# A change to a kernel

A Trainium2 kernel in raw Bass. Each change is traced through the code before it is run; then its result is given, and at the end why.

## The inputs

From the reference program:

~~~python
kernel_name = 'mk_flamingo_gated_d4_seqx_r4_c39a11'
~~~

The reference program's inputs, by name, type and shape:

~~~text
x: float32 [2, 1024, 256]
ctx_1024: float32 [2, 77, 256]
g_xattn: float32 [4]
g_ffn: float32 [4]
L0_ffn_w_gate: float32 [704, 256]
L0_ffn_w_up: float32 [704, 256]
L0_ffn_w_down: float32 [256, 704]
L1_xattn_Wq: float32 [256, 256]
L1_xattn_bq: float32 [256]
L1_xattn_Wk: float32 [256, 256]
L1_xattn_bk: float32 [256]
L1_xattn_Wv: float32 [256, 256]
L1_xattn_bv: float32 [256]
L1_xattn_We: float32 [256, 256]
L1_xattn_be: float32 [256]
L1_ffn_W1: float32 [256, 1024]
L1_ffn_b1: float32 [1024]
L1_ffn_W2: float32 [1024, 256]
L1_ffn_b2: float32 [256]
L2_xattn_ln_gamma: float32 [256]
L2_xattn_ln_beta: float32 [256]
L2_xattn_w_q: float32 [256, 1024]
L2_xattn_w_kv: float32 [256, 2048]
L2_xattn_w_out: float32 [1024, 256]
L2_xattn_b_out: float32 [256]
L2_xattn_gate: float32 [1]
L2_ffn_kernel: float32 [256, 256]
L2_ffn_bias: float32 [256]
L2_ffn_a: float32 [256, 16]
L2_ffn_b: float32 [16, 256]
L3_xattn_Wq: float32 [256, 256]
L3_xattn_bq: float32 [256]
L3_xattn_Wk: float32 [256, 256]
L3_xattn_bk: float32 [256]
L3_xattn_Wv: float32 [256, 256]
L3_xattn_bv: float32 [256]
L3_xattn_Wo: float32 [256, 256]
L3_xattn_bo: float32 [256]
L3_ffn_gate_w: float32 [16, 256]
L3_ffn_w_gate: float32 [16, 256, 128]
L3_ffn_w_up: float32 [16, 256, 128]
L3_ffn_w_down: float32 [16, 128, 256]
L3_ffn_sw_gate: float32 [256, 128]
L3_ffn_sw_up: float32 [256, 128]
L3_ffn_sw_down: float32 [128, 256]
~~~

## The kernel

This version passes the check below. Parts that the changes do not touch are left out, as marked.

~~~python
from contextlib import ExitStack
import concourse.bass as bass
from concourse import mybir
from concourse.alu_op_type import AluOpType as ALU
F32 = mybir.dt.float32
F32R = mybir.dt.float32r
BF16 = mybir.dt.bfloat16
I32 = mybir.dt.int32
ACT = mybir.ActivationFunctionType
AX_X = mybir.AxisListType.X
AX_XY = mybir.AxisListType.XY
RMAX = bass.bass_isa.ReduceOp.max
P = 128
D = 256
KD = D // P
B, S = 2, 1024
T = B * S // P
TB = T // B
SK = 77
H = 16
HK = H * SK
KT = -(-HK // P)
# ... lines 23 to 35 left out
SCORE_BANKS = [(0, 6), (6, 12), (12, 16)]
PT_CHUNKS = [(0, 4), (4, 8), (8, 10)]
# ... lines 38 to 59 left out
def has(t):
    return not isinstance(t, int) or 0 <= t < T
# ... lines 62 to 73 left out
def flamingo(nc, x_in, ctx_t, ctx_r, gates, tables, attn_in, bias_rows, fp4_in, ffn1_in, ffn2_in, moe_in,
             v_pairs, out):
    with ExitStack() as stack:
# ... lines 77 to 173 left out
        bank = [enter(nc.psum_tensor(f"bank{n}", [P, 512], F32)) for n in range(8)]
# ... lines 175 to 192 left out
        def link(dve, instruction):
            instruction.then_inc(chain, 1)
            dve.wait_ge(chain, chain_n.up())
# ... lines 196 to 199 left out
        FRONT = ("stat_ready", "rstd_ready", "xn_ready", "tr_filled", "tr_copied")
# ... lines 201 to 204 left out
        a_s = {l: stage_sems(f"att{l}", *FRONT, "s_ready", "s_read", "exp_done", "o_ready", "on_ready", "y_ready",
# ... lines 206 to 226 left out
        def ln_apply(dve, t, slot, s, dst):
            wait(dve, s["rstd_ready"], t + 1)
            return dve.tensor_scalar(dst, xt(t), mv[:, slot, 0:1], rstd[:, slot:slot + 1], ALU.subtract,
                                     ALU.mult)
        def transposes(pe, s, tr, blocks, banks):
            wait(pe, s["tr_copied"], tr.n - 1)
# ... lines 233 to 240 left out
        def take(act, s, tr, dst, rows, cols, banks, shape=None):
# ... lines 242 to 245 left out
            act.copy(dst, src).then_inc(s["tr_copied"], 1)
# ... lines 247 to 250 left out
        prob = [carve(work, at, (KT * P,)) for _ in range(2)]
# ... lines 252 to 290 left out
        OUT_BANKS = {1: [(0, 16)], 2: SCORE_BANKS, 3: [(0, 16)]}
# ... lines 292 to 328 left out
        before, total = {}, 0
        for part, l in (("kv", 3), ("bias", 3), ("kv", 2), ("bias", 2), ("kv", 1), ("bias", 1)):
# ... lines 331 to 398 left out
        def setup_vector(dve, part, l):
# ... lines 400 to 402 left out
            if part == "kv":
# ... lines 404 to 406 left out
                for t in range(nt):
# ... lines 408 to 416 left out
                    for bb in range(B):
                        kb = dve.tensor_tensor(
                            b["KB"][:, bb, t * hpt * SK:(t + 1) * hpt * SK].rearrange("p (h k) -> p h k", h=hpt),
                            b["kT"][:, t:t + 1, bb * SK:(bb + 1) * SK].to_broadcast([P, hpt, SK]),
                            hmask[e][:, :, None].to_broadcast([P, hpt, SK]), ALU.mult)
# ... lines 422 to 427 left out
                dve.tensor_copy(b["qbB"], b["qb"][:, :, None].to_broadcast([P, nt, 96])).then_inc(s["kb_ready"], 1)
# ... lines 429 to 439 left out
            if part == "bias":
                hi = hi_before[l]
                for t in range(nt):
                    for c0, c1 in head_chunks(hpt):
# ... lines 444 to 449 left out
                        dve.scalar_tensor_tensor(r, by_batch(bank[(nd - 1) % 4][0:64, 0:n * B * SK]),
                                                 float(e) ** -0.5, mid, ALU.mult,
                                                 ALU.subtract).then_inc(s["dve_read"], 1)
                        dve.wait_ge(s["dve_read"], nd)
                        link(dve, dve.tensor_copy(mid, r))
                        link(dve, dve.tensor_tensor(low, r[0:32], low, ALU.subtract))
        def crow_view(l, a, z, h0, n):
            return crow[l][a:z].rearrange("p (b x) -> p b x", b=B)[:, :, h0 * SK:(h0 + n) * SK]
# ... lines 458 to 488 left out
        def setup_pool(pool, l):
# ... lines 490 to 492 left out
            for bb in range(B):
                for j in range(3):
                    pool.tensor_tensor(vb[:, bb, :, j, 0:e], b["vp"][:, bb * KT:(bb + 1) * KT, :],
                                       pmask[:, :, j:j + 1].to_broadcast([P, KT, e]), ALU.mult)
# ... lines 497 to 522 left out
        def fp4_scale(dve, src, sc, inv, apply=True):
            link(dve, dve.tensor_reduce(sc, src.rearrange("p (a b) -> p a b", b=QB), AX_X, ALU.max,
                                        apply_absolute_value=True))
            link(dve, dve.tensor_scalar(sc, sc, 1.0 / 6.0, 1e-12, ALU.mult, ALU.max))
            link(dve, dve.reciprocal(inv, sc))
        def fp4_steps(dve, y, m, inv):
            link(dve, dve.scalar_tensor_tensor(
                y.rearrange("p (a b) -> p a b", b=QB), y.rearrange("p (a b) -> p a b", b=QB), NUDGE,
                inv[:, :, None].to_broadcast([y.shape[0], inv.shape[1], QB]), ALU.mult, ALU.mult))
# ... lines 532 to 554 left out
        def quantise_vector(dve, pieces):
            s = q_s
            for n in pieces:
# ... lines 558 to 569 left out
                sc, inv, m = wsc[n % 2][0:rows, 0:nb], winv[0:rows, 0:nb], wm[n % 2][0:rows, 0:cols]
                fp4_scale(dve, y, sc, inv)
# ... lines 572 to 575 left out
                else:
                    link(dve, ins)
                    link(dve, dve.tensor_tensor(y, y, m, ALU.add))
                    link(dve, dve.tensor_tensor(y, y, m, ALU.subtract))
                    y3 = y.rearrange("p (a b) -> p a b", b=QB)
                    dve.tensor_tensor(y3, y3, sc[:, :, None].to_broadcast([rows, nb, QB]),
                                      ALU.mult).then_inc(s["vector_ready"], 1)
                    dve.wait_ge(s["vector_ready"], n // 2 + 1)
        def misc_vector(dve):
# ... lines 585 to 589 left out
            link(dve, dve.tensor_reduce(small[0:NE, 8:9], wgs, AX_X, ALU.add))
            dve.tensor_scalar(small[0:NE, 9:10], small[0:NE, 8:9], 1e-24, None, ALU.max).then_inc(s["misc"], 1)
            dve.wait_ge(s["bias_hi"], 1)
            link(dve, dve.tensor_tensor(brest, braw[0:64], brow[0:64, :], ALU.subtract))
            link(dve, dve.tensor_copy(brow[0:64, :], brest))
            dve.tensor_tensor(brow[0:32, :], brest[0:32], brow[0:32, :], ALU.subtract)
# ... lines 596 to 601 left out
            link(dve, dve.tensor_scalar(w, w, MAGIC_INT, None, ALU.subtract))
# ... lines 603 to 610 left out
        def misc_pool(pool):
            s = q_s
            pc = 1
            for n in POOL_PIECES:
                y, rows, cols = fp4_piece(n)
                nb = cols // QB
                sc, m = wsc[n % 2][0:rows, 0:nb], wm[n % 2][0:rows, 0:cols]
                pool.wait_ge(s["m_ready"], n // 2 + 1)
                for op in (ALU.add, ALU.subtract):
# ... lines 620 to 623 left out
                pool.tensor_tensor(y3, y3, sc[:, :, None].to_broadcast([rows, nb, QB]),
# ... lines 625 to 631 left out
        def quantised_tensor(pe, part):
            s, na = q_s, before[part]
            def unit(blocks):
# ... lines 635 to 639 left out
            if part == "gate_up":
                for piece in range(4):
                    pe.wait_ge(s["pool_ready" if piece in POOL_PIECES else "vector_ready"], piece // 2 + 1)
                    y = fp4_piece(piece)[0]
                    for k in range(KD):
                        unit([(y[:, r * D + k * P:r * D + (k + 1) * P], r * FR) for r in range(4)])
                        na += 1
            if part == "down":
                pe.wait_ge(s["pool_ready"], 3)
                pe.wait_ge(s["vector_ready"], 3)
                for kt in range(0, FP // P, 2):
                    unit([(raw_d[:, rt, (kt + j) * P:(kt + j + 1) * P], j * D + rt * P)
                          for j in range(2) for rt in range(2)])
                    na += 1
            if part == "gate_w":
                pe.wait_ge(s["gw"], 1)
                unit([(wgs[:, k * P:(k + 1) * P], k * NE) for k in range(KD)])
# ... lines 657 to 664 left out
        def quantised_scalar(act, part):
            na = before[part]
            def unit(dst, cols, parts=None):
# ... lines 668 to 672 left out
            if part == "gate_up":
                for piece in range(4):
                    mat, half = piece // 2, piece % 2
                    for k in range(KD):
                        c = mat * FI + half * 4 * FR
                        unit(wguT[:, k, c:c + 4 * FR], 4 * FR)
                        na += 1
            if part == "down":
                for kt in range(0, FP // P, 2):
                    unit(wdT[:, kt:kt + 2, :], 2 * D, 2)
                    na += 1
            if part == "gate_w":
                unit(gwT[:], KD * NE, KD)
# ... lines 686 to 700 left out
        def split_pool(pool, l, n):
# ... lines 702 to 704 left out
            pool.tensor_tensor(lo, raw, hi.bitcast(F32), ALU.subtract).then_inc(w_lo_done, 1)
        TR34 = (3, 4)
        def att0_tensor(pe):
            s, tr = a_s[0], Count()
            def step(t, p):
                if has(t):
                    pe.wait_ge(s["tr_copied"], tr.n)
# ... lines 712 to 715 left out
                    last.then_inc(s["s_ready"], 1)
                if has(t - 1):
                    pe.wait_ge(s["exp_done"], t)
                    transposes(pe, s, tr, [(prob[1 - p][:, 0:SK], SK)], TR34)
# ... lines 720 to 723 left out
                if has(t - 1):
                    pe.wait_ge(s["tr_copied"], pt_unit)
# ... lines 726 to 731 left out
        def att0_scalar(act):
            s, tr = a_s[0], Count()
            def step(t, p):
# ... lines 735 to 738 left out
                if has(t):
                    act.wait_ge(s["s_read"], t + 1)
                    act.activation(prob[p][:, 0:SK], bank[p][:, 0:SK], ACT.Exp,
# ... lines 742 to 744 left out
        def att0_vector(dve):
            s = a_s[0]
            def step(t, p):
                if has(t):
                    dve.wait_ge(s["s_ready"], t + 1)
                    dve.tensor_reduce(small[:, p:p + 1], bank[p][:, 0:SK], AX_X, ALU.max,
                                      negate=True).then_inc(s["s_read"], 1)
# ... lines 752 to 771 left out
                first = 2
                for t in range(4):
                    ln_root(pool, t, t % 2, s)
                    if t:
                        split_pool(pool, "vw", t - 1)
                split_pool(pool, "vw", 3)
            with pool.Fori(first, T // 2) as i:
                for p in range(2):
                    ln_root(pool, 2 * i + p, p, s)
                if split:
                    for p in range(2):
                        split_pool(pool, l, 2 * i + p - 2)
            for n in range(T - 2, {1: T, 3: NE + 1}[l]) if split else ():
                split_pool(pool, l, n)
            end_stage(pool, "pool")
        def att_tensor(pe, l):
            s, tr = a_s[l], Count()
            e = WIDTH[l]
            nt = H * e // P
            ob = OUT_BANKS[l]
            no = len(ob)
            ot_units = max(1, nt // 4)
            v_cols = KT * 3 * (e + 1)
            row = {1: 0, 2: 2, 3: 4}[l]
            def step(t, p):
                if has(t):
                    pe.wait_ge(s["tr_copied"], tr.n)
                    for j, (h0, h1) in enumerate(SCORE_BANKS):
                        wait(pe, s["s_read"], 3 * t - 2 + j)
                        n, col = (h1 - h0) * SK, (t // TB) * HK + h0 * SK
                        dst = bank[j][:, 0:n]
                        for k in range(KD):
                            pe.matmul(dst, xnT[p][:, k, :], A[l][:, k, bass.ds(col, n)], start=k == 0, stop=False)
                        pe.matmul(dst, ones3[:], crow[l][:, bass.ds(col, n)], start=False,
                                  stop=True).then_inc(s["s_ready"], 1)
                if has(t - 2):
                    for u in range(ot_units):
                        n = min(4, nt)
                        pe.wait_ge(s["on_ready"], no * (t - 2) + (1 if no == 1 else 2 + u))
                        transposes(pe, s, tr, [(onorm[:, k * P:(k + 1) * P], P) for k in range(n * u, n * u + n)],
                                   TR34)
                    ot_unit = tr.n
                units = []
                if has(t - 1):
                    pe.wait_ge(s["exp_done"], t)
                    for c0, c1 in PT_CHUNKS:
                        transposes(pe, s, tr, [(prob[1 - p][:, k * P:(k + 1) * P], P) for k in range(c0, c1)], TR34)
                        units.append(tr.n)
                        if len(units) == 2:
                            if has(t - 2):
                                project(t, ot_unit)
                            values(t, 0, units, p)
                elif has(t - 2):
                    project(t, ot_unit)
                if has(t + 1):
                    pe.wait_ge(s["xn_ready"], t + 2)
                    transposes(pe, s, tr, [(xn[1 - p][:, k * P:(k + 1) * P], P) for k in range(KD)], TR34)
                if has(t - 1):
                    values(t, 1, units, p)
            def project(t, ot_unit):
                pe.wait_ge(s["tr_copied"], ot_unit)
                wait(pe, s["y_read"], t - 2)
                for k in range(nt):
                    pe.matmul(bank[7][:, 0:D], onormT[:, k, :], Wo[l][:, k, :], start=k == 0, stop=False)
                pe.matmul(bank[7][:, 0:D], ones3[:], brow[:, row * D:(row + 1) * D], start=False,
                          stop=True).then_inc(s["y_ready"], 1)
            def values(t, part, units, p):
                v0 = ((t - 1) // TB) * v_cols
                work_list = []
                for g, (h0, h1) in enumerate(ob):
                    for k in range(KT):
                        a, z = tile_heads(k)
                        a2, z2 = max(a, h0), min(z, h1 - 1)
                        if a2 <= z2:
                            work_list.append((g, k, a2, z2, a))
                first_half = [w for w in work_list if w[1] < 4 and (no == 1 or w[0] == 0)]
                items = first_half if part == 0 else [w for w in work_list if w not in first_half]
                for g, k, a, z, a0 in items:
                    mine = [w for w in work_list if w[0] == g]
                    h0 = ob[g][0]
# ... lines 852 to 858 stand in the diff
                                     Vb[l][:, bass.ds(v0 + (k * 3 + a - a0) * (e + 1), (z - a + 1) * (e + 1))],
                                     start=mine[0][1] == k, stop=mine[-1][1] == k, skip_group_check=True)
                    if mine[-1][1] == k:
                        last.then_inc(s["o_ready"], 1)
            pipeline(pe, -1, step, [(tr, 2 * (4 + ot_units))], T + 1)
            end_stage(pe, "pe")
        def att_scalar(act, l):
            s, tr = a_s[l], Count()
            nt = H * WIDTH[l] // P
            ot_units = max(1, nt // 4)
            def step(t, p):
                if has(t - 2):
                    for u in range(ot_units):
                        n = min(4, nt)
                        take(act, s, tr, onormT[:, n * u:n * u + n, :], P, n * P, TR34, n)
                if has(t - 1):
                    for c0, c1 in PT_CHUNKS:
                        take(act, s, tr, probT[:, c0:c1, :], P, (c1 - c0) * P, TR34, c1 - c0)
                if has(t + 1):
                    take(act, s, tr, xnT[1 - p], P, D, TR34, KD)
                if has(t):
                    act.wait_ge(s["s_read"], 3 * t + 3)
                    act.activation(prob[p][:, 0:HK], prob[p][:, 0:HK], ACT.Exp).then_inc(s["exp_done"], 1)
                    if l in w_hi_done:
                        split_scalar(act, l, t)
            if l in w_hi_done:
                act.wait_ge(*{1: (ld["w1"], 32), 3: (ld["moe"], 16)}[l])
            pipeline(act, -1, step, [(tr, 2 * (4 + ot_units))], T + 1)
            if l == 3:
                split_scalar(act, l, NE)
            end_stage(act, "act")
        def att_vector(dve, l):
            s = a_s[l]
            e = WIDTH[l]
            ob = OUT_BANKS[l]
            no = len(ob)
            gate = {1: tg[:, 1:2], 2: tg2[:], 3: tg[:, 3:4]}[l]
            mx = small[:, 32:48]
            rs = small[:, 48:64]
            def step(t, p):
                if has(t):
                    for j, (h0, h1) in enumerate(SCORE_BANKS):
                        n = h1 - h0
                        sc = bank[j][:, 0:n * SK].rearrange("p (h k) -> p h k", h=n)
                        dve.wait_ge(s["s_ready"], 3 * t + j + 1)
                        link(dve, dve.tensor_reduce(mx[:, h0:h1], sc, AX_X, ALU.max))
                        dve.tensor_tensor(prob[p][:, h0 * SK:h1 * SK].rearrange("p (h k) -> p h k", h=n), sc,
                                          mx[:, h0:h1, None].to_broadcast([P, n, SK]),
                                          ALU.subtract).then_inc(s["s_read"], 1)
                if has(t + 1):
                    ln_apply(dve, t + 1, 1 - p, s, xn[1 - p]).then_inc(s["xn_ready"], 1)
                if has(t + 2):
                    ln_stats(dve, t + 2, p, s, twice=l == 2)
                if has(t - 2):
                    dve.wait_ge(s["y_ready"], t - 1)
                    dve.scalar_tensor_tensor(xt(t - 2), bank[7][:, 0:D], gate, xt(t - 2), ALU.mult,
                                             ALU.add).then_inc(s["y_read"], 1)
                if has(t - 1):
                    for g, (h0, h1) in enumerate(ob):
                        n = h1 - h0
                        o = bank[5 + (g + 1 - p) % 2][:, 0:n * (e + 1)].rearrange("p (h e) -> p h e", h=n)
                        dve.wait_ge(s["o_ready"], no * (t - 1) + g + 1)
                        link(dve, dve.reciprocal(rs[:, h0:h1], o[:, :, e]))
                        dve.tensor_tensor(onorm[:, h0 * e:h1 * e].rearrange("p (h e) -> p h e", h=n), o[:, :, 0:e],
                                          rs[:, h0:h1, None].to_broadcast([P, n, e]),
                                          ALU.mult).then_inc(s["on_ready"], 1)
            pipeline(dve, -2, step, [(chain_n, 2 * (3 + 2 + no))], T + 1)
            end_stage(dve, "dve")
        def three(a, b):
            return (a[0], b[0]), (a[0], b[1]), (a[1], b[0])
        V_ITEMS = [(g, k, max(tile_heads(k)[0], h0), min(tile_heads(k)[1], h1 - 1))
                   for g, (h0, h1) in enumerate(SCORE_BANKS) for k in range(KT)
                   if max(tile_heads(k)[0], h0) <= min(tile_heads(k)[1], h1 - 1)]
        def att2_tensor(pe):
            s, tr = a_s[2], Count()
            no = len(SCORE_BANKS)
            def scores(t, p, j):
                h0, h1 = SCORE_BANKS[j]
                wait(pe, s["s_read"], 3 * t - 2 + j)
                n, col = (h1 - h0) * SK, (t // TB) * HK + h0 * SK
                dst = bank[j][:, 0:n]
                for i, (x_, a) in enumerate(three((xT_hi[p], xT_lo[p]), (a2_hi, a2_lo))):
                    for k in range(KD):
                        pe.matmul(dst, x_[:, k, :], a[:, bass.ds(col + k * B * HK, n)],
                                  start=i == 0 and k == 0, stop=False)
                pe.matmul(dst, ones3[:], crow[2][:, bass.ds(col, n)], start=False, stop=True).then_inc(s["s_ready"], 1)
            def project(t, unit):
                pe.wait_ge(s["tr_copied"], unit)
                wait(pe, s["y_read"], t - 2)
                for k in range(8):
                    for i, (o, w) in enumerate(three((onT_hi, onT_lo), (vw_hi, vw_lo))):
                        pe.matmul(bank[7][:, 0:D], o[:, k, :], w[:, VC + k * D:VC + (k + 1) * D],
                                  start=k == 0 and i == 0, stop=False)
                pe.matmul(bank[7][:, 0:D], ones3[:], brow[:, 2 * D:3 * D], start=False,
                          stop=True).then_inc(s["y_ready"], 1)
            def values(t, p, part, units):
                v0 = ((t - 1) // TB) * KT * 3 * VW[2]
                first = [w for w in V_ITEMS if w[0] == 0 and w[1] < 4]
                for g, k, a, z in first if part == 0 else [w for w in V_ITEMS if w not in first]:
                    mine = [w[1] for w in V_ITEMS if w[0] == g]
# ... lines 959 to 965 stand in the diff
                                         v[:, bass.ds(v0 + (k * 3 + a - a0) * VW[2], (z - a + 1) * VW[2])],
                                         start=k == mine[0] and i == 0, stop=k == mine[-1] and i == 2,
                                         skip_group_check=True)
# ... lines 969 to 975 stand in the diff
                        transposes(pe, s, tr, [(onorm[:, k * P:(k + 1) * P], P) for k in range(4 * u, 4 * u + 4)], TR34)
# ... lines 977 to 986 stand in the diff
                        transposes(pe, s, tr, [(prob[1 - p][:, k * P:(k + 1) * P], P) for k in range(*PT_CHUNKS[j])],
                                   TR34)
                        units.append(tr.n)
                if has(t - 1) and isinstance(t, int) and t == 1:
                    pe.wait_ge(w_lo_done, T + T + 4)
                if has(t - 2):
                    project(t, on_unit)
                if has(t - 1):
                    values(t, p, 0, units)
                if has(t + 1):
                    pe.wait_ge(s["xn_ready"], t + 2)
                    transposes(pe, s, tr, [(xn[1 - p][:, k * P:(k + 1) * P], P) for k in range(KD)], TR34)
                if has(t - 1):
                    values(t, p, 1, units)
            pipeline(pe, -1, step, [(tr, 2 * 6)], T + 1)
            end_stage(pe, "pe")
        def att2_scalar(act):
            s, tr = a_s[2], Count()
            def take_high(dst, n):
                src = bank[TR34[tr.odd]][:, 0:n * P].rearrange("p (a b) -> p a b", a=n)
                act.wait_ge(s["tr_filled"], tr.up())
                act.copy(dst, src).then_inc(s["hi_done"], 1)
            def step(t, p):
                if has(t - 2):
                    for u in range(2):
                        take_high(onT_hi[:, 4 * u:4 * u + 4, :], 4)
                if has(t - 1):
                    for c0, c1 in PT_CHUNKS:
                        take_high(probT_hi[:, c0:c1, :], c1 - c0)
                if has(t + 1):
                    take_high(xT_hi[1 - p][:], KD)
                if isinstance(t, int) and t == -1:
                    for n in range(4):
                        split_scalar(act, "vw", n)
                if has(t):
                    act.wait_ge(s["s_read"], 3 * t + 3)
                    act.activation(prob[p][:, 0:HK], prob[p][:, 0:HK], ACT.Exp).then_inc(s["exp_done"], 1)
            pipeline(act, -1, step, [(tr, 2 * 6)], T + 1)
            end_stage(act, "act")
        def att2_vector(dve):
            s, tr = a_s[2], Count()
            e, no = WIDTH[2], len(SCORE_BANKS)
            mx, rs = small[:, 32:48], small[:, 48:64]
            def take_low(dst, hi, n):
                src = bank[TR34[tr.odd]][:, 0:n * P].rearrange("p (a b) -> p a b", a=n)
# ... lines 1032 to 1049 stand in the diff
                if has(t + 1):
                    ln_apply(dve, t + 1, 1 - p, s, xn[1 - p]).then_inc(s["xn_ready"], 1)
                if has(t + 2):
                    ln_stats(dve, t + 2, p, s, twice=True)
                if has(t + 1):
                    take_low(xT_lo[1 - p][:], xT_hi[1 - p][:], KD)
                if has(t - 2):
                    dve.wait_ge(s["y_ready"], t - 1)
                    dve.scalar_tensor_tensor(xt(t - 2), bank[7][:, 0:D], tg2[:], xt(t - 2), ALU.mult,
                                             ALU.add).then_inc(s["y_read"], 1)
                if has(t - 1):
                    for g, (h0, h1) in enumerate(SCORE_BANKS):
                        n = h1 - h0
                        o = bank[5 + (g + 1 - p) % 2][:, 0:n * VW[2]].rearrange("p (h e) -> p h e", h=n)
                        dve.wait_ge(s["o_ready"], no * (t - 1) + g + 1)
                        link(dve, dve.reciprocal(rs[:, h0:h1], o[:, :, e]))
                        dve.tensor_tensor(onorm[:, h0 * e:h1 * e].rearrange("p (h e) -> p h e", h=n), o[:, :, 0:e],
                                          rs[:, h0:h1, None].to_broadcast([P, n, e]),
                                          ALU.mult).then_inc(s["on_ready"], 1)
            pipeline(dve, -2, step, [(tr, 2 * 6), (chain_n, 2 * (3 + 2 + no))], T + 1)
            end_stage(dve, "dve")
        HALF = FI // 2
        TR45 = (4, 5)
        def ffn0_tensor(pe):
            s, tr = f_s[0], Count()
            def step(t, p):
                units = []
                xq_unit = tr.n
                if has(t - 2):
                    pe.wait_ge(s["hq_ready"], t - 1)
                    for c0, c1 in ((0, 4), (4, 6)):
                        transposes(pe, s, tr, [(hq[p][:, k * P:(k + 1) * P], P) for k in range(c0, c1)], TR45)
                        units.append(tr.n)
                if has(t):
                    pe.wait_ge(s["tr_copied"], xq_unit)
                    for c in range(4):
                        if c == 0:
                            wait(pe, s["silu_done"], t)
                        if c == 2:
                            wait(pe, s["h_done"], t)
                        for k in range(KD):
                            last = pe.matmul(bank[c][:, 0:HALF], xnT[p][:, k, :],
                                             wguT[:, k, c * HALF:(c + 1) * HALF], start=k == 0, stop=k == 1)
                        if c % 2:
                            last.then_inc(s["gu_ready"], 1)
                if has(t - 2):
                    wait(pe, s["y_read"], t - 3)
                    for k in range(FP // P):
                        pe.wait_ge(s["tr_copied"], units[k // 4])
                        last = pe.matmul(bank[6 + p][:, 0:D], hqT[:, k, :], wdT[:, k, :], start=k == 0,
                                         stop=k == FP // P - 1)
                    last.then_inc(s["y_ready"], 1)
                if has(t + 1):
                    pe.wait_ge(s["xn_ready"], t + 2)
                    transposes(pe, s, tr, [(xq[1 - p][:, k * P:(k + 1) * P], P) for k in range(KD)], TR45)
            pipeline(pe, -1, step, [(tr, 6)], T + 1)
            end_stage(pe, "pe")
        def ffn0_scalar(act):
            s, tr = f_s[0], Count()
            def step(t, p):
                if has(t - 2):
                    for c0, c1 in ((0, 4), (4, 6)):
                        take(act, s, tr, hqT[:, c0:c1, :], P, (c1 - c0) * P, TR45, c1 - c0)
                if has(t):
                    wait(act, s["h_done"], t)
                    act.wait_ge(s["gu_ready"], 2 * t + 1)
                    for c in range(2):
                        last = act.activation(sg[:, c, :], bank[c][:, 0:HALF], ACT.Silu)
                    last.then_inc(s["silu_done"], 1)
                if has(t + 1):
                    take(act, s, tr, xnT[1 - p], P, D, TR45, KD)
            pipeline(act, -1, step, [(tr, 6)], T + 1)
            end_stage(act, "act")
        NH, NX = FI // QB, D // QB
        def ffn0_vector(dve):
            s = f_s[0]
            def step(t, p):
                q = 1 - p
                if has(t + 1):
                    link(dve, ln_apply(dve, t + 1, q, s, xn[q]))
                    sc, inv = qsc[q][:, 48:48 + NX], qinv[:, 48:48 + NX]
                    fp4_scale(dve, xn[q], sc, inv)
                    fp4_steps(dve, xn[q], xm[q], inv).then_inc(s["mx_ready"], 1)
                if has(t):
# ... lines 1134 to 1142 left out
                    sc, inv = qsc[p][:, 0:NH], qinv[:, 0:NH]
                    fp4_scale(dve, hy[p], sc, inv)
# ... lines 1145 to 1153 left out
        def ffn0_pool(pool):
# ... lines 1155 to 1160 left out
            def finish(y, m, dst, sc, n):
                plink(pool.tensor_tensor(y, y, m, ALU.add))
                plink(pool.tensor_tensor(y, y, m, ALU.subtract))
                return pool.tensor_tensor(dst.rearrange("p (a b) -> p a b", b=QB),
                                          y.rearrange("p (a b) -> p a b", b=QB),
                                          sc[:, :, None].to_broadcast([P, n, QB]), ALU.mult)
# ... lines 1167 to 1181 left out
        def group_transposes(pe, s, tr, t, j):
            pe.wait_ge(s["xn_ready"], t + 1)
            wait(pe, s["tr_copied"], tr.n)
# ... lines 1185 to 1203 left out
        def ffn1_tensor(pe):
# ... lines 1205 to 1207 left out
            def up(g, at, m):
# ... lines 1209 to 1211 left out
                for n, (w, a, k) in enumerate(passes):
# ... lines 1213 to 1215 left out
            def down(g, m):
# ... lines 1217 to 1220 left out
                for j in range(GT):
                    for n, (h, w) in enumerate(((r_hi, w12_hi), (r_hi, w12_lo), (r_lo, w12_hi))):
# ... lines 1223 to 1231 left out
            def group(g, at, front, first=False):
                pe.wait_ge(s["tr_copied"], tr.n)
# ... lines 1234 to 1247 left out
        def ffn1_scalar(act):
# ... lines 1249 to 1253 left out
            def unit(g, m):
# ... lines 1255 to 1261 left out
            def group(g, next_at, front, pieces=()):
                for m in range(NM1):
                    unit(g, m)
# ... lines 1265 to 1274 left out
        def ffn1_vector(dve):
            s = f_s[1]
            def side(g1, at, m):
                if m <= GT:
                    group_front_vector(dve, s, m, g1 * GT)
                if 2 <= m < GT + 2:
# ... lines 1281 to 1283 left out
                    dve.tensor_tensor(xg_lo[:, :, cols], bank[5][:, 0:D].rearrange("p (a b) -> p a b", a=KD),
                                      xg_hi[:, :, cols].bitcast(F32), ALU.subtract).then_inc(s["tr_copied"], 1)
# ... lines 1286 to 1291 left out
            def group(g, next_at, front, first=False):
                for m in range(NM1):
# ... lines 1294 to 1296 left out
                    dve.tensor_tensor(r_lo[m % 2][:], rf[m % 2], r_hi[m % 2][:].bitcast(F32),
                                      ALU.subtract).then_inc(s["lo_done"], 1)
# ... lines 1299 to 1307 left out
        def ffn2_tensor(pe):
            s, tr = f_s[2], Count()
            def step(t, p):
# ... lines 1311 to 1313 left out
                if has(t):
                    pe.wait_ge(s["tr_copied"], tr.n - 1 if has(t + 1) else tr.n)
# ... lines 1316 to 1350 left out
        def weights(part, e, which, k=0):
            at = e * EW + which * KD * EH
            return part[:, at:at + D] if which == 2 else part[:, at + k * EH:at + (k + 1) * EH]
        def moe_tensor(pe):
            s, tr = f_s[3], Count()
            def side(g1, e):
                if e in XT_AT:
                    group_transposes(pe, s, tr, g1 * GT + e - 2, e - 2)
                if e == LG_AT:
                    pe.wait_ge(s["tr_copied"], tr.n)
                    cols = bass.ds(g1 * 512, 512)
                    passes = [(w, a, k) for w, a in ((gw_hi, x_hi), (gw_hi, x_lo), (gw_lo, x_hi)) for k in range(KD)]
                    for n, (w, a, k) in enumerate(passes):
# ... lines 1364 to 1367 left out
                if e == BT_AT:
                    pe.wait_ge(s["tr_copied"], tr.n)
# ... lines 1370 to 1375 left out
                if e == CT_AT:
                    pe.wait_ge(s["comb_ready"], g1 + 1)
                    pe.wait_ge(s["tr_copied"], tr.n)
# ... lines 1379 to 1382 left out
            def gate_up(g, e):
                cols = bass.ds(g * 512, 512)
                for which, freed in ((0, "silu_done"), (1, "u_read")):
                    wait(pe, s[freed], prev_unit(g, e))
                    passes = [(w, a, k) for w, a in ((ew_hi, x_hi), (ew_hi, x_lo), (ew_lo, x_hi)) for k in range(KD)]
                    for n, (w, a, k) in enumerate(passes):
# ... lines 1389 to 1395 left out
            def down(g, e):
# ... lines 1397 to 1399 left out
                for j in range(GT):
                    for n, (h, w) in enumerate(((h_hi, ew_hi), (h_hi, ew_lo), (h_lo, ew_hi))):
# ... lines 1402 to 1432 left out
        def moe_scalar(act):
            s, tr = f_s[3], Count()
            def side(g1, e):
# ... lines 1436 to 1440 left out
                if e == LG_AT:
                    act.wait_ge(s["tr_filled"], tr.up())
                    act.copy(lgT, bank[5][0:NE, :]).then_inc(s["tr_copied"], 1)
                if e == BT_AT:
                    act.wait_ge(s["tr_filled"], tr.up())
                    act.copy(lg, bank[5][:, 0:GT * NE].rearrange("p (a b) -> p a b", a=GT)
                             ).then_inc(s["tr_copied"], 1)
# ... lines 1448 to 1450 left out
                if e == CT_AT:
                    act.wait_ge(s["tr_filled"], tr.up())
                    act.copy(combT, bank[5][0:96, :]).then_inc(s["tr_copied"], 1)
            def unit(g, e):
# ... lines 1455 to 1460 left out
            def group(g, front):
                for e in range(NU):
                    unit(g, e)
# ... lines 1464 to 1471 left out
        def moe_vector(dve):
# ... lines 1473 to 1475 left out
            dve.tensor_tensor(gw_lo[:], gwT[:], gw_hi[:].bitcast(F32), ALU.subtract).then_inc(s["gw_ready"], 1)
            def side(g1, e):
                if e - 1 in XT_AT:
# ... lines 1479 to 1481 left out
                    dve.tensor_tensor(x_lo[:, :, cols], bank[5][:, 0:D].rearrange("p (a b) -> p a b", a=KD),
                                      x_hi[:, :, cols].bitcast(F32), ALU.subtract).then_inc(s["tr_copied"], 1)
# ... lines 1484 to 1490 left out
                if e == Z_AT:
                    dve.wait_ge(s["rn_ready"], g1 + 1)
                    dve.wait_ge(s["tr_copied"], 7 * g1 + 6)
                    dve.tensor_tensor(lg, lg, small[:, 4:8, None].to_broadcast([P, GT, NE]),
                                      ALU.mult).then_inc(s["z_ready"], 1)
                if e == TOP_AT:
# ... lines 1497 to 1507 left out
                    link(dve, dve.tensor_reduce(small[:, 40:44], rep, AX_X, ALU.add))
                    link(dve, dve.reciprocal(small[:, 44:48], small[:, 40:44]))
                    for r in range(3):
                        last = dve.tensor_tensor(comb[:, :, 32 * r:32 * r + NE], rep,
                                                 small[:, 44:48, None].to_broadcast([P, GT, NE]), ALU.mult)
                    last.then_inc(s["comb_ready"], 1)
                if e == SPLIT_AT:
                    dve.wait_ge(s["tr_copied"], 7 * g1 + 7)
# ... lines 1516 to 1518 left out
                    link(dve, dve.tensor_tensor(combT[0:64], combT[0:64], two, ALU.subtract))
                    settle(dve)
                    link(dve, dve.tensor_copy(two, combT[0:64]))
                    dve.tensor_tensor(one, combT[0:32], one, ALU.subtract).then_inc(s["parts_ready"], 1)
            def unit(g, e, between):
# ... lines 1524 to 1535 left out
                dve.tensor_tensor(h_lo[slot(e)][:], hf[e % 2], h_hi[slot(e)][:].bitcast(F32),
                                  ALU.subtract).then_inc(s["h_ready"], 1)
# ... lines 1538 to 1543 left out
            def group(g, front, first=False):
                for e in range(NU):
                    unit(g, e, lambda: side(g + 1, e) if front else None)
# ... lines 1547 to 1666 left out
        def zero_pads(pool):
            for q in prob:
# ... lines 1669 to 1773 left out
~~~

## The check

Each version is built for the chip and then run in the instruction-level simulator with its race detector on. The run must end, and the outputs must be finite and agree with the reference within bounds. A version can fail by a data race, a semaphore race, a deadlock, NaN or inf, wrong values, a read of memory that it has not written, or a refusal by the build. The simulator fills memory that was never written with NaN and refuses most reads of bytes that still belong to an earlier tile. The race detector takes semaphore waits and drains, with what follows from them, as order. Queue order serves between TensorE's matmuls and transposes, except in the row-tile case below; on another engine it does not order a compute instruction's write after an earlier compute instruction's read, whatever the distance. It also counts as data races, when nothing orders them, two engines on one PSUM bank and 32-partition quadrant, reads included; two matmuls from different row tiles of one tiling mode into one bank and quadrant; and two Pool instructions in which different Q7 cores both read or both write the same 16 partitions, the cores being counted from each operand's start partition. A wait on an engine's compute instruction covers its earlier compute instructions. Most reads of SBUF or PSUM bytes last written under another tensor's name are refused, padding included.

## Change 1, to the kernel above

~~~diff
--- before.py
+++ after.py
@@ -852,7 +852,8 @@
                     if mine[0][1] == k:
                         wait(pe, s["on_ready"], no * (t - 1) + g - 1)
                     unit = [n for n, (c0, c1) in enumerate(PT_CHUNKS) if c0 <= k < c1][0]
-                    pe.wait_ge(s["tr_copied"], units[unit])
+                    if k == PT_CHUNKS[unit][0]:
+                        pe.wait_ge(s["tr_copied"], units[unit])
                     odd = (g + (1 - p)) % 2
                     dst = bank[5 + odd][:, (a - h0) * (e + 1):(z + 1 - h0) * (e + 1)]
                     last = pe.matmul(dst, probT[:, k, :],
@@ -959,7 +960,8 @@
                     h0, a0 = SCORE_BANKS[g][0], tile_heads(k)[0]
                     if k == mine[0]:
                         wait(pe, s["on_ready"], no * (t - 1) + g - 1)
-                    pe.wait_ge(s["tr_copied"], units[k // 4])
+                    if (g, k) == (0, 0) or (part == 1 and (g, k) in ((0, 4), (1, 8))):
+                        pe.wait_ge(s["tr_copied"], units[k // 4])
                     dst = bank[5 + (g + 1 - p) % 2][:, (a - h0) * VW[2]:(z + 1 - h0) * VW[2]]
                     for i, (q, v) in enumerate(three((probT_hi, probT_lo), (vw_hi, vw_lo))):
                         last = pe.matmul(dst, q[:, k, :],
@@ -969,7 +971,9 @@
                     if k == mine[-1]:
                         last.then_inc(s["o_ready"], 1)
             def step(t, p):
-                x_unit = tr.n
+                if has(t):
+                    pe.wait_ge(s["tr_copied"], tr.n)
+                    scores(t, p, 0)
                 if has(t - 2):
                     for u in range(2):
                         pe.wait_ge(s["on_ready"], no * (t - 2) + 2 + u)
@@ -977,10 +981,8 @@
                     on_unit = tr.n
                 units = []
                 for j in range(3):
-                    if has(t):
-                        if j == 0:
-                            pe.wait_ge(s["tr_copied"], x_unit)
-                        scores(t, p, j)
+                    if has(t) and j < 2:
+                        scores(t, p, j + 1)
                     if has(t - 1):
                         if j == 0:
                             pe.wait_ge(s["exp_done"], t)
@@ -1032,18 +1034,23 @@
                 dve.wait_ge(s["hi_done"], tr.up())
                 dve.tensor_tensor(dst, src, hi.bitcast(F32), ALU.subtract).then_inc(s["tr_copied"], 1)
             def step(t, p):
+                def shift(j):
+                    h0, h1 = SCORE_BANKS[j]
+                    n = h1 - h0
+                    sc = bank[j][:, 0:n * SK].rearrange("p (h k) -> p h k", h=n)
+                    dve.wait_ge(s["s_ready"], 3 * t + j + 1)
+                    link(dve, dve.tensor_reduce(mx[:, h0:h1], sc, AX_X, ALU.max))
+                    dve.tensor_tensor(prob[p][:, h0 * SK:h1 * SK].rearrange("p (h k) -> p h k", h=n), sc,
+                                      mx[:, h0:h1, None].to_broadcast([P, n, SK]),
+                                      ALU.subtract).then_inc(s["s_read"], 1)
+                if has(t):
+                    shift(0)
                 if has(t - 2):
                     for u in range(2):
                         take_low(onT_lo[:, 4 * u:4 * u + 4, :], onT_hi[:, 4 * u:4 * u + 4, :], 4)
-                for j, (h0, h1) in enumerate(SCORE_BANKS):
-                    if has(t):
-                        n = h1 - h0
-                        sc = bank[j][:, 0:n * SK].rearrange("p (h k) -> p h k", h=n)
-                        dve.wait_ge(s["s_ready"], 3 * t + j + 1)
-                        link(dve, dve.tensor_reduce(mx[:, h0:h1], sc, AX_X, ALU.max))
-                        dve.tensor_tensor(prob[p][:, h0 * SK:h1 * SK].rearrange("p (h k) -> p h k", h=n), sc,
-                                          mx[:, h0:h1, None].to_broadcast([P, n, SK]),
-                                          ALU.subtract).then_inc(s["s_read"], 1)
+                for j in range(3):
+                    if has(t) and j < 2:
+                        shift(j + 1)
                     if has(t - 1):
                         c0, c1 = PT_CHUNKS[j]
                         take_low(probT_lo[:, c0:c1, :], probT_hi[:, c0:c1, :], c1 - c0)
~~~

### Trace

1. The hunks in order.
 - Hunk 1, `att_tensor.values`: the `tr_copied` wait is kept only where `k == PT_CHUNKS[unit][0]`; it guards `probT`.
 - Hunk 2, `att2_tensor.values`: the `tr_copied` wait is kept only for `(g, k) == (0, 0)`, or in part 1 for (0, 4) and (1, 8); it guards `probT_hi` and `probT_lo`.
 - Hunk 3, `att2_tensor.step`: `x_unit` goes; a wait on `tr.n` and `scores(t, p, 0)` move ahead of the onorm transposes (bank 0, `s_ready`).
 - Hunk 4: the loop over j issues `scores(t, p, j + 1)` for j = 0, 1 (banks 1, 2).
 - Hunk 5, `att2_vector.step`: `shift(0)` goes ahead of the onT `take_low` calls, and `shift(1)`, `shift(2)` come at j = 0, 1 (banks 0 to 2, `mx`, `prob[p]`, `s_read`).

2. Hunk 1. For l = 1 and 3, `OUT_BANKS` is `[(0, 16)]`, so the single g walks k = 0..9. Part 0 takes k = 0..3 and waits at k = 0 for `units[0]`. Part 1 takes k = 4..9, waiting at k = 4 for `units[1]` and at k = 8 for `units[2]`. Each chunk's first tile waits before its others are read, and the count only rises. Later reads need nothing more.

3. WAR in the same place: could ScalarE overwrite `probT` while matmuls still read it? The next write comes after a `tr_filled` from transposes queued behind those matmuls, and matmuls complete in program order (the Trainium skill, TensorE page). No gap there.

4. Hunk 3, semaphore progress. Let N be `tr.n` on entering a middle step t. PE waits `tr_copied` >= N. The last of these is `take_low(xT_lo...)` in VectorE's step t-1, which needs nothing from PE's step t. `scores(t, p, 0)` then waits `s_read` >= 3t-2, given by `shift(0)` of t-1. VectorE's `shift(0)` waits `s_ready` >= 3t+1, which PE now raises before the onorm transposes. PE's onorm units are N+1 and N+2, the prob units N+3, N+4, N+5, the xn unit N+6. The wait inside `transposes` is `tr.n - 1`: N+1 before unit N+3, N+2 before N+4, N+3 before N+5. VectorE delivers: shift 0, copies N+1, N+2, shift 1, N+3, shift 2, N+4, N+5. Scores 1 is issued before unit N+3 and scores 2 before N+4, so no wait points forward. No cycle.

5. Hunk 5, data. `shift(0)` now writes `prob[p]` sooner. Its previous reader is PE's prob transposes of step t-1. `s_ready` 3t+1 comes from a matmul behind those transposes; the older Exp on this buffer was awaited by PE in step t-1. The rewrite is ordered. `mx` is rewritten after several `link` waits of step t-1 that cover its earlier read. The number of `link` calls is unchanged at two kinds, three shifts and three reciprocals, so `chain_n` agrees.

6. Hunk 2: which items exist? `tile_heads` is left out, but the columns fix it: `prob` holds head h at columns 77h..77h+76, and tile k covers 128k..128k+127. The heads are k=0: 0-1, 1: 1-3, 2: 3-4, 3: 4-6, 4: 6-8, 5: 8-9, 6: 9-11, 7: 11-13, 8: 13-14, 9: 14-15. With `SCORE_BANKS` (0,6), (6,12), (12,16):
 - g=0: k = 0, 1, 2, 3
 - g=1: k = 3, 4, 5, 6, 7
 - g=2: k = 7, 8, 9
 Head 5 ends at column 461, below 512, so (0, 4) is no item. Head 11 ends at 923, below 1024, so (1, 8) is no item. Neither part 1 condition is ever met: the only `tr_copied` wait left in `values` is the one for N+3.

7. Does something else order the part 1 reads in a middle step? Before part 1, with `has(t + 1)`, PE calls `transposes` for xn, whose `wait(pe, s["tr_copied"], tr.n - 1)` is N+4 = `units[1]`. It also waits `xn_ready` >= t+2, and VectorE's `ln_apply` for that stands after all three prob `take_low` calls in its queue; a wait on it covers them, N+5 included. The middle steps are sound by accident of neighbours.

8. The tail: T = 16. Step t = 15 has `has(14)` true and `has(16)` false, so both waits of step 7 vanish. What remains for g=2? At k = 7, `wait(pe, s["on_ready"], no * (t - 1) + g - 1)` is 3·14+1 = 43, raised by VectorE's group 0 normalisation in step 15, after its prob `take_low` calls. Tiles 8 and 9 are therefore covered.

9. For g=1 at t = 15: at k = 3 the wait is `on_ready` >= 42, reached in VectorE's step 14. Tiles k = 4..7 read `probT_hi[:, k, :]` and `probT_lo[:, k, :]`, with `probT_lo[:, 4:8, :]` written by `take_low` at j = 1, which makes `tr_copied` N+4. PE's waits in that step ahead of those reads, apart from those on `on_ready`, which go no higher than 42, are:
 - `tr_copied` N at entry, then N+1, N+2, N+3 through the transposes;
 - `on_unit` = N+2 and `y_read` >= 13 in `project`, the latter met in VectorE's step 14;
 - `units[0]` = N+3 in part 0;
 - `exp_done` 15, and `s_read` up to 45, all of step 14 or earlier.
 None reaches N+4. ScalarE's write of `probT_hi[:, 4:8]` raises only `hi_done`, which VectorE waits for ahead of N+4; PE does not. Hence both reads of tiles 4 to 7 are unordered with their writes.

10. Step t = 16 repeats this: `has(15)` is true and `has(17)` false, there are no scores, and the waits stop at N+3 before g=1. The missing lines of `pipeline` and `transposes` do not alter it as printed: the steps at 15 and 16 must run with integer t, since a symbolic t would make `has(t + 1)` true beyond T.

11. Would the result also be wrong? PE has `project` and four g=0 tiles between, so the copies probably land in time. A missing wait can hardly produce NaN, since `probT` was written in earlier steps. No deadlock arises from removed waits either.

12. Weighing: the reordering of hunks 3 to 5 holds, and so does hunk 1. Hunk 2 names two pairs that no work item has, and in the last two value steps nothing replaces the wait for the second prob chunk. The forecast is that the race detector reports a data race between TensorE's reads of `probT_hi`/`probT_lo` tiles 4 to 7 and the ScalarE/VectorE writes.

Verdict before the run: it fails with a data race (chance of passing: 5 in 100).

### Result

The version failed with a data race.

~~~text
RaceCondition: Single-core race (core 0)
READ(probT_hi_63) without proper synchronization with prior op WRITE(probT_hi_63) which is Activation instruction #517, but this READ is only synchronized with Activation instructions through #516.
Prior Instruction I-7097 : ACT TensorCopy wait:S[att2_tr_filled]>=88 out=[dt.float32r@probT_hi_63_set+512:[[1280, 128], [1, 512]]] in=[dt.float32@bank4_set:[[512, 128], [1, 512]]]  update:S[att2_hi_done]++1
Current Instruction I-3526 :  PE Matmult out=[dt.float32@bank6_set:[[512, 128], [1, 198]]] in=[dt.float32r@vw_hi_54_set+2772:[[6008, 128], [1, 198]], dt.float32r@probT_hi_63_set+512:[[1280, 128], [1, 128]]] start_tensor_calc=False stop_tensor_calc=False tile_size=(128, 128) tile_position=(0, 0) 
~~~

## Trying a fix

Step 9 found this race. `probT_hi_63_set+512` is tile 4, the 198-column output in `bank6` belongs to g=1, and `att2_tr_filled` >= 88 is N+4 at t = 15, where N = 84. The pairs must name real first uses: (1, 4) and (2, 8).

~~~diff
--- before.py
+++ after.py
@@ -961,5 +961,5 @@
                     if k == mine[0]:
                         wait(pe, s["on_ready"], no * (t - 1) + g - 1)
-                    if (g, k) == (0, 0) or (part == 1 and (g, k) in ((0, 4), (1, 8))):
+                    if (g, k) in ((0, 0), (1, 4), (2, 8)):
                         pe.wait_ge(s["tr_copied"], units[k // 4])
                     dst = bank[5 + (g + 1 - p) % 2][:, (a - h0) * VW[2]:(z + 1 - h0) * VW[2]]
~~~

The waits now stand before the first reads of tiles 0, 4 and 8, so the waits for `units[0]`, `units[1]` and `units[2]` each precede their chunk in every step, the tail included. PE has already issued all three transposes that those counts need, so no wait points forward. Tiles 3 and 7, shared by two groups, follow waits already made. The remaining risk is a second race in the reordered score and shift work, which the first message could have hidden. Chance of passing: 91 in 100.

The patched version passed the check.

The pass confirms that the corrected condition closes the reported race and that no second one stood behind it in the reordered score and shift work. It proves no hunk alone, and the patched version was not run on a chip. The patch cures the fault. In middle steps the `xn_ready` wait already covers both added waits, so new order comes only at t = 15 and 16. There it comes from the wait at (1, 4) alone, because the `on_ready` wait of step 8 already covers N+5 before tile 8. No part of the change is given up.

## Why change 1 failed

Engines run unsynchronised except through semaphores, as the architecture overview of the Trainium skill says, so TensorE needs a wait that covers each prob chunk before its first read. Before the change, `values` waited for `units[k // 4]` at every item, and that held in the tail too. A chip would be exposed as well: nothing holds the matmul back from the previous tile's probabilities. How often it would lose the race is not run.

The trace in hindsight. Step 9 decided it, resting on step 6's list of items, which recounts correctly. The counts of steps 7 to 9 hold too: `tr.n - 1` gives N+4 before the xn unit, and `on_ready` is 42 for g=1 and 43 for g=2.

One count is short. Step 5 lists only three shifts and three reciprocals as `link` calls, while `chain_n, 2 * (3 + 2 + no)` counts eight a step, so two more likely stand in left-out code. The diff leaves their number alone, and the step's conclusion holds.

Step 6 inferred the left-out `tile_heads`; the width and weight offset in the message bear it out. Step 10 inferred that the left-out `pipeline` runs the tail as integers, and the race at t = 15 agrees with that. Step 11's "probably land in time" is a guess that the result leaves open.

The failing run stopped at its first race, so it did not show t = 16 or the `probT_lo` pair, which is unordered by the same count. The pass of the patched version agrees with step 12 on hunk 1 and on the reordering of hunks 3 to 5.

To carry over. When a per-item wait is thinned to listed index pairs, enumerate the real items to see that each pair occurs and comes before every read that its wait must guard, then check the last steps, where waits under `has(t + 1)` no longer cover the reads.
